# A change to a kernel

A Trainium2 kernel in Tile for eight cores. Each change is traced through the code before it is run; then its result is given, and at the end why.

## The inputs

From the reference program:

~~~python
kernel_name = 'mk_adaln_d1_jaxref_r2_bbaf8e'
~~~

The reference program's inputs, by name, type and shape, before any split over the cores:

~~~text
L0_attn_x: bfloat16 [4, 4096, 512]
L0_attn_w_in: bfloat16 [1024, 512]
L0_attn_b_in: bfloat16 [1024]
L0_attn_w_dt: bfloat16 [512, 512]
L0_attn_b_dt: bfloat16 [512]
L0_attn_A_log: bfloat16 [512, 16]
L0_attn_w_B: bfloat16 [16, 512]
L0_attn_b_B: bfloat16 [16]
L0_attn_w_C: bfloat16 [16, 512]
L0_attn_b_C: bfloat16 [16]
L0_attn_D: bfloat16 [512]
L0_attn_w_out: bfloat16 [512, 512]
L0_attn_b_out: bfloat16 [512]
L0_attn_gamma: bfloat16 [512]
L0_attn_beta: bfloat16 [512]
L0_ffn_Win: bfloat16 [512, 64]
L0_ffn_bin_: bfloat16 [64]
L0_ffn_W1: bfloat16 [64, 16]
L0_ffn_b1: bfloat16 [64, 16]
L0_ffn_W2: bfloat16 [64, 16]
L0_ffn_b2: bfloat16 [64]
L0_ffn_Wout: bfloat16 [64, 512]
L0_ffn_bout: bfloat16 [512]
L0_c: bfloat16 [4, 512]
L0_wmod: bfloat16 [512, 3072]
~~~

## The kernel

This version passes the check below. Parts that the changes do not touch are left out, as marked.

~~~python
import concourse.bass as bass
import concourse.tile as tile
from concourse import mybir
from concourse.libnrt import (
    PhysicalAddress,
    get_dma_mask_from_physical,
    logical_to_physical_core_id,
)
from contextlib import ExitStack
BF = mybir.dt.bfloat16
F32 = mybir.dt.float32
ALU = mybir.AluOpType
AF = mybir.ActivationFunctionType
PSUM = bass.MemoryType.PSUM
POOL = mybir.EngineType.Pool
SP = mybir.EngineType.SP
NOSYNC = mybir.DependencyInfo(mybir.DependencyClass.NoSync, mybir.DependencyReason.DATA)
P = 128
D = 512
KT = 4
N = 16
CH = [512, 1024, 1024, 1024, 512]
BASE = [sum(CH[:i]) for i in range(len(CH))]
NCH = len(CH)
TM = max(CH)
ENG = 8
ENGP = 16
NDA = 5
LA = 4
NC_ = 4
EPS = 1e-5
SQ = 512.0 ** -0.5
def input_shard_spec():
    ab = ("core_a", "core_b")
    return {
        "L0_attn_x": (ab, None, None),
        "L0_c": (ab, None),
        "L0_attn_w_dt": ("hbm", None),
        "L0_attn_b_dt": ("hbm",),
        "L0_attn_A_log": ("hbm", None),
        "L0_attn_D": ("hbm",),
    }
def _pick(mask, n):
    bits = [b for b in range(16) if mask >> b & 1][:n]
    assert len(bits) == n, (mask, n)
    return sum(1 << b for b in bits)
def kernel(tc, ins, outs):
# ... lines 48 to 52 left out
    with es:
        cpool = es.enter_context(tc.tile_pool(name="const", bufs=1))
        gath = [nc.dram_tensor(f"gath{c}", [8, CH[c] // 256, P, D], BF) for c in range(NCH)]
        cdram = [nc.dram_tensor(f"cdram{c}", [N, CH[c]], BF) for c in range(NCH)]
        def const(shape, dt, name):
            return cpool.tile(shape, dt, name=name)
# ... lines 59 to 88 left out
        gts = [const([65, TM // 2], BF, f"gt{i}") for i in range(2)]
        yT = [const([P, 4, CH[c] // 2], BF, f"yT{c}") for c in range(NCH)]
        hTs = [const([P, KT * TM], BF, f"hT{i}") for i in range(2)]
        carry = [const([P, N], F32, f"carry{db}") for db in range(2)]
        hT = [hTs[c % 2][:, 0 : KT * CH[c]].rearrange("p (h k t) -> p h k t", h=2, k=KT) for c in range(NCH)]
        def hcols(c, k, h):
            return hT[c][:, h, k, :] if CH[c] > 512 else hT[c][:, :, k, :]
        xpool = es.enter_context(tc.tile_pool(name="xp", bufs=4))
        lnp = es.enter_context(tc.tile_pool(name="lnp", bufs=1))
        p4 = es.enter_context(tc.tile_pool(name="p4", bufs=4))
        mm = es.enter_context(tc.tile_pool(name="mm", bufs=2, space=PSUM))
        bps = es.enter_context(tc.tile_pool(name="bps", bufs=2, space=PSUM))
        yps = es.enter_context(tc.tile_pool(name="yps", bufs=1, space=PSUM))
        def mmt(shape, dt=F32):
            if R.get("tail"):
                return pmt(shape, dt)
            return mm.tile(shape, dt, name="mm")
        R = {}
        ST = {c: {} for c in range(NCH)}
        def ln_bn(c, nt, part=None):
            st = ST[c]
            if part in (None, 0, "s"):
                st["bn"] = p4.tile([P, 4, 6], F32, name="bn")
                st["mv"] = p4.tile([P, 4, 2], F32, name="bnmv")
# ... lines 113 to 119 left out
            if part in (None, 2, "s"):
                rs = st["rs"] = p4.tile([P, 4], F32, name="rs")
                nc.gpsimd.tensor_scalar(rs[:, 0:nt], mv[:, 0:nt, 1], EPS, None, ALU.add)
                nc.gpsimd.tensor_tensor(rs[:, 0:nt], rs[:, 0:nt], nhalf[:, 0:nt], ALU.pow)
            if part in (None, 3):
                st["xn"] = lnp.tile([P, 4, D], BF, name="xn")
                for i in range(nt):
                    nc.vector.tensor_scalar(st["xn"][:, i, :], st["x"][:, i, :], mv[:, i, 0:1], st["rs"][:, i : i + 1], ALU.subtract, ALU.mult)
        def ln_act(c, nt):
            st = ST[c]
            v = {}
            def tl(n):
                if n not in v:
                    v[n] = p4.tile([P, 4], F32, name=n)
                return v[n]
            def a(i):
                def f():
                    if i == 0:
                        v["junk"] = lnp.tile([P, D], BF, name="junk")
                    nc.scalar.activation(v["junk"][:], st["x"][:, i, :], AF.Identity, accum_out=tl("sm")[:, i : i + 1])
                return f
            def b():
                nc.scalar.activation(tl("nb")[:, 0:nt], tl("sm")[:, 0:nt], AF.Identity, scale=-SQ / 512.0)
            def s(i):
                def f():
                    nc.scalar.activation(v["junk"][:], st["x"][:, i, :], AF.Square, bias=tl("nb")[:, i : i + 1], scale=SQ, accum_out=tl("ss")[:, i : i + 1])
                return f
            def r():
                rs, nm = tl("rs"), tl("nm")
                nc.gpsimd.tensor_scalar(rs[:, 0:nt], tl("ss")[:, 0:nt], EPS, None, ALU.add)
                nc.gpsimd.tensor_tensor(rs[:, 0:nt], rs[:, 0:nt], nhalf[:, 0:nt], ALU.pow)
                nc.gpsimd.tensor_tensor(nm[:, 0:nt], tl("sm")[:, 0:nt], rs[:, 0:nt], ALU.mult)
                nc.gpsimd.tensor_scalar(nm[:, 0:nt], nm[:, 0:nt], -1.0 / 512.0, None, ALU.mult)
            def n(i):
                def f():
                    if i == 0:
                        st["xn"] = lnp.tile([P, 4, D], BF, name="xn")
                    nc.scalar.activation(st["xn"][:, i, :], st["x"][:, i, :], AF.Identity, bias=tl("nm")[:, i : i + 1], scale=tl("rs")[:, i : i + 1])
                return f
            return [a(i) for i in range(nt)], b, [s(i) for i in range(nt)], r, [n(i) for i in range(nt)]
        mk = lambda name, bufs: es.enter_context(tc.tile_pool(name=name, bufs=bufs, reuse_waits="tile"))
# ... lines 161 to 163 left out
        def diag0(hn, q):
            st = ST[0]
            if q == 0:
                st["dg", hn] = pdg.tile([P, 4096], BF, name=f"dg{hn}")[:].rearrange("p (j r e) -> p j r e", j=4, e=8)
            nc.vector.tensor_tensor(
                st["dg", hn][:, q], masks[1][:], st["bt"][:, q, hn * 8 : hn * 8 + 8].unsqueeze(1).to_broadcast([P, P, 8]), ALU.mult
            )
        ENGS = {mybir.EngineType.PE, mybir.EngineType.Activation, mybir.EngineType.DVE, POOL, SP}
        rr = {"i": 0}
        def pmt(shape, dt=F32):
            rr["i"] += 1
            pool, name = ((mm, "mm"), (bps, "b"), (mm, "mm"), (bps, "b"), (yps, "y"))[rr["i"] % 5]
            return pool.tile(shape, dt, name=name)
        def mod_cols(w, off, i, eng, pt):
            for m in range(4):
                for k in range(KT):
                    nc.tensor.matmul(pt[:, m : m + 1], w[:, k, off + m * P : off + (m + 1) * P], cs[:, k : k + 1], start=(k == 0), stop=(k == KT - 1))
            eng(modT[:, i * 4 : i * 4 + 4], pt[:])
        ms = ExitStack()
        ms.enter_context(tc.manual_schedule(engines=ENGS))
        x0 = xpool.tile([P, 4, D], BF, name="x")
        nc.sync.dma_start(out=x0[:], in_=x[0, 0:512, :].rearrange("(i p) d -> p i d", p=P))
        ST[0]["x"] = x0
        with tc.tile_pool(name="setup", bufs=1) as sp:
            def stile(shape, dt, name):
                return sp.tile(shape, dt, name=name)
# ... lines 190 to 212 left out
            nc.sync.dma_start(out=wx[:], in_=g["a_w_in"][0:512, :].rearrange("(t p) d -> p t d", p=P))
            for h_ in (1, 0):
                nc.sync.dma_start(out=wmod[:, :, h_ * D : (h_ + 1) * D], in_=g["wmod"][:, h_ * D : (h_ + 1) * D].rearrange("(t p) d -> p t d", p=P))
            nc.sync.dma_start(out=wxz[:, 0:2, :], in_=g["a_w_in"][bass.ds(half * 256, 256), :].rearrange("(t p) d -> p t d", p=P))
            nc.sync.dma_start(out=wxz[:, 2:4, :], in_=g["a_w_in"][bass.ds(half * 256 + 512, 256), :].rearrange("(t p) d -> p t d", p=P))
# ... lines 218 to 251 left out
            for k in range(KT):
# ... lines 253 to 256 left out
                if k % 2 == 0:
                    nc.scalar.activation(o_, i_, AF.Identity, bias=modT[:, k : k + 1], scale=ca1[:, k : k + 1])
                else:
                    nc.vector.tensor_scalar(o_, i_, ca1[:, k : k + 1], modT[:, k : k + 1], ALU.mult, ALU.add)
            pt = pmt([P, 4])
# ... lines 262 to 267 left out
            nc.vector.tensor_tensor(bBC[:], pt[0:32, 2:3], bCb[:], ALU.add)
            nc.gpsimd.tensor_copy(bX[:], bxzb[:, 0:2])
            nc.gpsimd.tensor_copy(bZ[:], bxzb[:, 2:4])
            nc.gpsimd.tensor_scalar(bZh[:], bZ[:], 0.5, None, ALU.mult)
            nc.gpsimd.tensor_copy(Df[:], Db[:])
            for db in range(2):
                nc.gpsimd.tensor_scalar(diagD[:, db, :], ident[:], Df[:, db : db + 1], None, ALU.mult)
            ptc = pmt([32, 512])
            for k in range(KT):
                nc.tensor.matmul(ptc[:], wT[:, k, 768:800], hcols(0, k, 0), start=(k == 0), stop=(k == KT - 1))
            nc.vector.tensor_scalar(cT[:, 0:512], ptc[:], bBC[:], None, ALU.add)
            nc.gpsimd.dma_start(out=cdram[0][:, :], in_=cT[16:32, 0:512])
            def proj0(m, fn, bias, key):
                ST[0][key] = p3.tile([P, TM], BF, name=key[0])
                pt = pmt([P, 512])
                for k in range(KT):
                    nc.tensor.matmul(pt[:], wT[:, k, m * P : (m + 1) * P], hcols(0, k, 0), start=(k == 0), stop=(k == KT - 1))
                if fn is None:
                    nc.vector.tensor_scalar(ST[0][key][:, 0:512], pt[:], bias, None, ALU.add)
                else:
                    nc.scalar.activation(ST[0][key][:, 0:512], pt[:], fn, bias=bias)
            proj0(4, AF.Softplus, bDT[:, 0:1], ("dt", 0))
            pt = pmt([P, 4, N], BF)
            for j in range(4):
                nc.tensor.transpose(pt[:, j, :], cT[0:16, j:512:4], ident[0:16, 0:16])
            ST[0]["bt"] = p2.tile([P, 8, N], BF, name="bt")
            nc.vector.tensor_copy(ST[0]["bt"][:, 0:4], pt[:])
            proj0(5, AF.Softplus, bDT[:, 1:2], ("dt", 1))
            for k in range(KT):
                pt = pmt([P, D], BF)
                for t in range(4):
                    nc.tensor.transpose(pt[:, t * P : (t + 1) * P], wxz[:, t, k * P : (k + 1) * P], ident[:])
                nc.vector.tensor_copy(wT[:, k, 0:512], pt[:])
                if k < 2:
                    diag0(0, k)
            proj0(0, None, bX[:, 0:1], ("xs", 0))
            nc.vector.tensor_tensor(u0[:], ST[0]["dt", 0][:, 0:512], ST[0]["xs", 0][:, 0:512], ALU.mult)
            pt = pmt([P, 4, P], BF)
            for j in range(4):
                nc.tensor.transpose(pt[:, j, :], u0[:, j:512:4], ident[:])
            diag0(0, 2)
            ST[0]["ut", 0] = p3.tile([P, 8, P], BF, name="ut")
            nc.vector.tensor_copy(ST[0]["ut", 0][:, 0:4], pt[:])
            diag0(0, 3)
        p1 = mk("p1", 1)
        pda = mk("pda", NDA)
        p6 = mk("p6", NC_)
        ph = mk("ph", 4)
        cc = es.enter_context(
            tc.collective(
                replica_groups=[list(range(8))],
                shared_outs=[t[:] for t in yT] + [t[:] for t in hTs] + [t[:, :, :, :] for t in gath],
                sems=3 * NCH,
            )
        )
        def late_setup(lp):
            def lt(shape, dt, name):
                return lp.tile(shape, dt, name=name)
            work = []
            onesf = lt([P, P], F32, "onesf")
            onesb = lt([P, P], BF, "onesb")
            wm = {}
            sm = {}
            def c0():
                nc.gpsimd.memset(onesb[:], 1.0)
                for q in range(2):
                    nc.gpsimd.tensor_copy(masks[2][q * 64 : (q + 1) * 64, :, :], ident[q * 64 : (q + 1) * 64, q * 64 : (q + 1) * 64].unsqueeze(2).to_broadcast([64, 64, 8]))
            def c1():
                nc.gpsimd.memset(onesf[:], 1.0)
                nc.gpsimd.memset(nmean[:], -1.0 / 512.0)
                nc.gpsimd.memset(mcol[:], 1.0 / 512.0)
                nc.gpsimd.memset(mcol2[:, 0:1], -1.0 / 512.0)
                nc.gpsimd.memset(mcol2[:, 1:2], -SQ / 512.0)
                nc.gpsimd.memset(e0[:], 0.0)
                nc.gpsimd.memset(e0[0:1, :], 1.0)
                for gt in gts:
                    nc.gpsimd.memset(gt[64:65, :], 1.0)
            work.append((10, c0))
            work.append((26, c1))
            def small(name, shape, src):
                sm[name] = lt(shape, BF, name)
                nc.sync.dma_start(out=sm[name][:], in_=src)
            def ldm(i):
                wm[i] = xpool.tile([P, KT, D], BF, name="x")
                nc.sync.dma_start(out=wm[i][:], in_=g["wmod"][:, i * D : (i + 1) * D].rearrange("(t p) d -> p t d", p=P))
            def loads():
                load_own(1)
                ldm(2)
            def loads2():
                ldm(3)
                small("w1", [64, N], g["f_W1"][:, :])
                small("w2", [64, N], g["f_W2"][:, :])
                sm["wo"] = lt([P, KT, D], BF, "wo")
                nc.sync.dma_start(out=sm["wo"][:], in_=g["a_w_out"][:, :].rearrange("(t p) d -> p t d", p=P))
                small("gam", [P, 4], g["a_gamma"][:].rearrange("(t p) -> p t", p=P))
                small("bet", [P, 4], g["a_beta"][:].rearrange("(t p) -> p t", p=P))
                small("boutB", [P, D], g["a_b_out"][:].partition_broadcast(P))
                small("win", [P, KT, 64], g["f_Win"][:, :].rearrange("(t p) m -> p t m", p=P))
                small("b1b", [P, 8], g["f_b1"][:, :].flatten().rearrange("(g p) -> p g", p=P))
                small("b2b", [64, 1], g["f_b2"][:].unsqueeze(1))
                small("binb", [64, 1], g["f_bin_"][:].unsqueeze(1))
                sm["woxr"] = lt([65, D], BF, "woxr")
                nc.sync.dma_start(out=sm["woxr"][0:64, :], in_=g["f_Wout"][:, :])
                nc.sync.dma_start(out=sm["woxr"][64:65, :], in_=g["f_bout"][:].unsqueeze(0))
                load_own(0)
            work.append((-2, loads))
            work.append((-1, loads2))
            def mods(i):
                def f():
                    mod_cols(wm[i], 0, i, nc.scalar.copy, mmt([P, 4]))
                    if i < 4:
                        ldm(i + 2)
                return f
            def clamp(src, dst):
                s = lt([P, 4], F32, "cls")
                m = lt([P, 4], F32, "clm")
                nc.vector.tensor_scalar(s[:], src, 0.0, 2.0, ALU.is_ge, ALU.mult)
                nc.vector.scalar_tensor_tensor(m[:], src, -1.0, src, ALU.mult, ALU.max)
                nc.vector.tensor_scalar(m[:], m[:], 0.25, None, ALU.max)
                nc.vector.scalar_tensor_tensor(dst, s[:], -1.0, m[:], ALU.add, ALU.mult)
            def rows(col):
                dgf = lt([P, 4, P], BF, "dgf")
                pt = mmt([P, D])
                for k in range(KT):
                    nc.vector.tensor_scalar(dgf[:, k, :], ident[:], col[:, k : k + 1], None, ALU.mult)
                    nc.tensor.matmul(pt[:, k * P : (k + 1) * P], onesb[:], dgf[:, k, :], start=True, stop=True)
                return pt
            def wo_tr(k):
                def f():
                    pt = mmt([P, D])
                    for t in range(4):
                        nc.tensor.matmul(pt[:], sm["wo"][:, t, k * P : (k + 1) * P], nmean[:], start=(t == 0), stop=False)
                    for t in range(4):
                        nc.tensor.matmul(pt[:, t * P : (t + 1) * P], sm["wo"][:, t, k * P : (k + 1) * P], ident[:], start=False, stop=(t == 3))
                    nc.scalar.copy(woT[:, k, :], pt[:])
                return f
# ... lines 404 to 406 left out
            def bo():
                mu = lt([P, 1], F32, "mu")
                jk = lnp.tile([P, D], BF, name="junk")
                nc.scalar.activation(jk[:], sm["boutB"][:], AF.Identity, scale=-1.0 / 512.0, accum_out=mu[:])
                nc.scalar.activation(boutR[:], sm["boutB"][:], AF.Identity, bias=mu[:])
            work.append((29, bo))
            lv = {}
            def ga():
                gac = lt([P, 4], F32, "gac")
                clamp(modT[:, 8:12], gac[:])
                gg = lt([P, 4], F32, "gg")
                nc.vector.tensor_tensor(gg[:], gac[:], sm["gam"][:], ALU.mult)
                nc.vector.tensor_tensor(Btc[:], gac[:], sm["bet"][:], ALU.mult)
                lv["G"] = rows(gg)
            def ga2():
                nc.scalar.copy(Gm[:], lv.pop("G")[:])
# ... lines 423 to 427 left out
            def gb():
                gbc = lt([P, 4], F32, "gbc")
                clamp(modT[:, 20:24], gbc[:])
                lv["g"] = rows(gbc)
            def gb2():
                lv["w"] = lt([65, D], F32, "woxf")
                nc.vector.tensor_tensor(lv["w"][:], sm["woxr"][:], lv.pop("g")[0:65, :], ALU.mult)
                lv["t"] = rows(Btc)
            def gb3():
                woxf = lv["w"]
                nc.vector.tensor_tensor(woxf[64:65, :], woxf[64:65, :], lv.pop("t")[64:65, :], ALU.add)
                nc.scalar.copy(wox[:], woxf[:])
# ... lines 440 to 442 left out
            def wi():
                cb1 = lt([P, 4], F32, "cb1")
                nc.vector.tensor_scalar(cb1[:], modT[:, 16:20], 1.0, None, ALU.add)
                sbb = lt([P, 4], BF, "sbb")
                nc.vector.tensor_copy(sbb[:], modT[:, 12:16])
                wf = lt([P, KT, 64], F32, "wf")
                for k in range(KT):
                    nc.vector.tensor_scalar(wf[:, k, :], sm["win"][:, k, :], cb1[:, k : k + 1], None, ALU.mult)
                pt = mmt([64, 1])
                for k in range(KT):
                    nc.tensor.matmul(pt[:], sm["win"][:, k, :], sbb[:, k : k + 1], start=(k == 0), stop=(k == KT - 1))
                lv["sb"], lv["wf"] = pt, wf
            def wi2():
                wf = lv["wf"]
                nc.vector.tensor_tensor(sbias[:], lv.pop("sb")[:], sm["binb"][:], ALU.add)
                pt = mmt([P, 64])
                for k in range(KT):
                    nc.tensor.matmul(pt[:], onesf[:], wf[:, k, :], start=(k == 0), stop=(k == KT - 1))
                lv["wm"] = pt
            def wi3():
                pt, wf = lv.pop("wm"), lv["wf"]
                wm_ = lt([P, 64], F32, "wmean")
                nc.vector.tensor_scalar(wm_[:], pt[:], 1.0 / 512.0, None, ALU.mult)
                nc.vector.tensor_tensor(winc[:, :, 0:64], wf[:], wm_[:].unsqueeze(1).to_broadcast([P, KT, 64]), ALU.subtract)
                nc.vector.memset(winc[:, :, 64:65], 1.0 / 512.0)
# ... lines 468 to 471 left out
            def e12():
                m64 = ident[0:64, 0:64].unsqueeze(2).to_broadcast([64, 64, N])
                nc.gpsimd.tensor_tensor(E1[:].rearrange("m g (a i) -> m (g a) i", i=N), m64, sm["w1"][:].unsqueeze(1).to_broadcast([64, 64, N]), ALU.mult)
            def e12a():
                m64 = ident[0:64, 0:64].unsqueeze(2).to_broadcast([64, 64, N])
                E2 = lt([64, 8, P], BF, "E2")
                nc.gpsimd.tensor_tensor(E2[:].rearrange("m g (a i) -> m (g a) i", i=N), m64, sm["w2"][:].unsqueeze(1).to_broadcast([64, 64, N]), ALU.mult)
                st_e["E2"] = E2
            def e12b():
                E2 = st_e["E2"]
                pt = mmt([P, 8, 64], BF)
                for q in range(8):
                    nc.tensor.transpose(pt[:, q, :], E2[:, q, :], ident[0:64, 0:64])
                nc.scalar.copy(W2b[:], pt[:])
                nc.gpsimd.tensor_copy(b1c[:], sm["b1b"][:])
                nc.gpsimd.tensor_copy(b2c[:], sm["b2b"][:])
# ... lines 488 to 491 left out
        def arms(engines):
            for arm in tc.SwitchCoreId(engines, n=512):
                lg = arm.logical
                me = lg % 8
                base = lg - me
                node = arm.node_id_4
                def target(r, n=ENG):
                    ph = logical_to_physical_core_id(base + r, node, trn_type="TRN2")
                    pa = PhysicalAddress.from_phys(ph, node_id=node)
                    m = get_dma_mask_from_physical(int(arm) % 128, ph)
                    return dict(pid=pa.pnc, routing_id=arm.pa.rid, dma_engine_mask=_pick(m, n))
                yield me, target
        def load_own(c):
            if c >= NCH:
                return
            nt = CH[c] // 256
            t = xpool.tile([P, 4, D], BF, name="x")
            nc.sync.dma_start(
                out=t[:, 0:nt, :], in_=x[0, bass.ds(half * (CH[c] // 2) + BASE[c], CH[c] // 2), :].rearrange("(i p) d -> p i d", p=P)
            )
            ST[c]["x"] = t
        NS = 32 * NCH
        sched = {}
        def at(slot, f):
            sched.setdefault(slot, []).append(f)
        def planA12(c, o, bn=False):
# ... lines 518 to 520 left out
            if bn:
                at(o, lambda: ln_bn(c, nt, 0))
                at(o + 1, lambda: ln_bn(c, nt, 1))
                at(o + 2, lambda: ln_bn(c, nt, 2))
                at(o + 5, lambda: ln_bn(c, nt, 3))
                t0 = o + 6
            else:
                fa, fb, fsq, fr, fn = ln_act(c, nt)
                for i in range(nt):
# ... lines 530 to 533 left out
                at(o + 4, fr)
                t0 = o + 10
            def tr(k):
                def f():
                    if k == 0:
                        st["hres"] = p3.tile([P, KT * TM // 2], BF, name="hres")[:, 0 : KT * th].rearrange("p (k t) -> p k t", k=KT)
                    pt = mmt([P, th], BF)
                    for i in range(nt):
                        nc.tensor.transpose(pt[:, i * P : (i + 1) * P], st["xn"][:, i, k * P : (k + 1) * P], ident[:])
                    nc.scalar.activation(st["hres"][:, k, :], pt[:], AF.Identity, bias=modT[:, k : k + 1], scale=ca1[:, k : k + 1])
                return f
            for k in range(KT):
                at(t0 + (k if bn else 2 * (k // 2)), tr(k))
            def send():
                for me, target in arms([POOL]):
                    dst = hT[c][:, me % 2, :, :]
                    cc.remote_dma(dst, st["hres"], remote_sem=cc.sems[2 * NCH + c], **target(me ^ 1, ENGP))
                    cc.remote_dma(dst, st["hres"], remote_sem=cc.sems[2 * NCH + c], **target(me, ENGP))
                cc.wait_inc(cc.sems[2 * NCH + c], 2 * ENGP, acquire=[hT[c]])
            at(t0 + 3, send)
        def partsA3(c):
            st = ST[c]
            T = CH[c]
            J = T // P
            nh = T // 512
            def bc(h):
                def f():
                    if h == 0:
                        st["cT"] = p1.tile([32, TM], BF, name="cT")
                    cT = st["cT"]
                    pt = mmt([32, 512])
                    for k in range(KT):
                        nc.tensor.matmul(pt[:], wT[:, k, 768:800], hcols(c, k, h), start=(k == 0), stop=(k == KT - 1))
                    nc.scalar.activation(cT[:, h * 512 : (h + 1) * 512], pt[:], AF.Identity, bias=bBC[:])
                    if h == nh - 1:
                        nc.sync.dma_start(out=cdram[c][:, :], in_=cT[16:32, 0:T])
                return f
            def btr():
                pt = mmt([P, J, N], BF)
                for j in range(J):
                    nc.tensor.transpose(pt[:, j, :], st["cT"][0:16, j:T:J], ident[0:16, 0:16])
                bt = p2.tile([P, 8, N], BF, name="bt")
                st["btp"] = pt
                st["bt"] = bt
            def btr2():
                nc.scalar.copy(st["bt"][:, 0:J], st.pop("btp")[:])
            def proj(m, h):
                db, kind = m % 2, m // 2
                key = (("xs", "zs", "dt")[kind], db)
                def f():
                    if h == 0:
                        st[key] = p3.tile([P, TM], BF, name=key[0])
                    pt = mmt([P, 512])
                    for k in range(KT):
                        nc.tensor.matmul(pt[:], wT[:, k, m * P : (m + 1) * P], hcols(c, k, h), start=(k == 0), stop=(k == KT - 1))
                    fn = (AF.Identity, AF.Silu, AF.Softplus)[kind]
                    return nc.scalar.activation(st[key][:, h * 512 : (h + 1) * 512], pt[:], fn, bias=(bX, bZ, bDT)[kind][:, db : db + 1])
                return f
            def dtx(db):
                def f():
                    u = p1.tile([P, TM], BF, name="u")
                    nc.vector.tensor_tensor(u[:, 0:T], st["dt", db][:, 0:T], st["xs", db][:, 0:T], ALU.mult)
                    st["u"] = u
                def f2():
                    u = st["u"]
                    pt = mmt([P, J, P], BF)
                    for j in range(J):
                        nc.tensor.transpose(pt[:, j, :], u[:, j:T:J], ident[:])
                    ut = p3.tile([P, 8, P], BF, name="ut")
                    nc.scalar.copy(ut[:, 0:J], pt[:])
                    st["ut", db] = ut
                return f, f2
            def diag(hn, q):
                def f():
                    if q == 0:
                        st["dg", hn] = pdg.tile([P, 4096], BF, name=f"dg{hn}")[:].rearrange("p (j r e) -> p j r e", j=J, e=8)
                    jj = J // 4
                    rg = P * 512 // T
                    (nc.gpsimd if hn == 1 and q < 2 and c > 1 else nc.vector).tensor_tensor(
                        st["dg", hn][:, q * jj : (q + 1) * jj],
                        masks[T // 512][:].unsqueeze(1).to_broadcast([P, jj, rg, 8]),
                        st["bt"][:, q * jj : (q + 1) * jj, hn * 8 : hn * 8 + 8].unsqueeze(2).to_broadcast([P, jj, rg, 8]),
                        ALU.mult,
                    )
                return f
            return bc, (btr, btr2), proj, dtx, diag, nh
        hold = {"on": False, "q": []}
        def emit_exp(f):
            if hold["on"]:
                hold["q"].append(f)
            else:
                f()
        def planA3(c, o):
            bc, btr, proj, dtx, diag, nh = partsA3(c)
            for h in range(nh):
                at(o + (14 if c == 1 else 16) + 2 * h, bc(h))
            for f in btr:
                at(o + (17 if c == 1 else 20), f)
            for h in range(nh):
                at(o + 17 + 2 * h, proj(0, h))
                at(o + 20 + h, proj(1, h))
            def on():
                hold["on"] = True
            def off():
                hold["on"] = False
                for f in hold["q"]:
                    f()
                hold["q"].clear()
            def group(ms_, first):
                grp = [proj(m, h) for m in ms_ for h in range(nh)]
                at(first, on)
                for i, f in enumerate(grp):
                    at(first + (i + 1) // 2, f)
                at(first + len(grp) // 2, off)
            if c == 1:
                group((4, 5), o + 22)
            else:
                group((4, 5) if c + 1 < NCH else (4, 5, 2, 3), o + 23)
            if c + 1 < NCH:
                group((2, 3), o + (40 if c == 1 else 35))
            for db in range(2):
                f1, f2 = dtx(db)
                at(o + 26 + 2 * db, f1)
                at(o + 27 + 2 * db, f2)
            for q in range(4):
                at(o + 25 + q, diag(0, q))
                at(o + 32 + (2 * q if q < 2 and c > 1 else q), diag(1, q))
        STEADY = dict(
            w=9, mn=7, pre=(9, 11, 13, 15), r1=16, d1=18, x1=(19, 20, 21, 22), s0=25, s0b=28, sT=29,
            ffn=(30, 30, 31, 31, 32, 32, 33, 33), g=34, fin=(37, 38, 39, 40), send=41, out=(46, 47, 48, 49),
        )
        FIRST = dict(STEADY, pre=(11, 13))
        LAST3 = dict(
            w=8, mn=6, pre=(8, 9, 11, 13), r1=14, d1=15, x1=(16, 17, 18, 19), s0=20, s0b=22, sT=23,
            ffn=(24, 24, 25, 25, 26, 26, 27, 27), g=28, fin=(29, 30, 31, 32), send=33, out=(38, 39, 40, 41),
        )
        LAST2 = dict(
            w=7, mn=4, pre=(8, 9, 10, 11), r1=12, d1=13, x1=(14, 14, 15, 15), s0=16, s0b=19, sT=20,
            ffn=(20, 20, 21, 21, 22, 22, 23, 23), g=24, fin=(25, 26, 27, 28), send=None,
        )
        TAIL = dict(
            w=0, mn=-2, pre=(1, 2), r1=4, d1=5, x1=(6, 7, 8, 9), s0=10, s0b=12, sT=13,
            ffn=(14, 14, 15, 15, 16, 16, 17, 17), g=18, fin=(19, 20),
        )
        def planC(c, o, S, tail=False):
            st = ST[c]
            th = CH[c] // 2
            nt = th // P
            def wait():
                cc.wait_inc(cc.sems[c], 2 * ENGP, acquire=[yT[c][:]], block_collective=True)
            at(o + S["w"], wait)
            def means():
                pt = mmt([P, 4, 2])
                for i in range(nt):
                    for k in range(KT):
                        nc.tensor.matmul(pt[:, i, :], st["hres"][:, k, i * P : (i + 1) * P], mcol2[:], start=(k == 0), stop=(k == KT - 1))
                st["mn"] = p4.tile([P, 4, 2], F32, name="mn1")
                nc.scalar.copy(st["mn"][:, 0:nt], pt[:, 0:nt])
            at(o + S["mn"], means)
            def pre(i):
                def f():
                    if i == 0:
                        st["yG"] = R["pc"].tile([P, 4, D], BF, name="yG")
                        st["ss"] = p4.tile([P, 4], F32, name="ss2")
                    pt = mmt([P, D])
                    nc.tensor.matmul(pt[:], e0[:], boutR[:], start=True, stop=False)
                    for k in range(KT):
                        nc.tensor.matmul(pt[:, k * P : (k + 1) * P], st["hres"][:, k, i * P : (i + 1) * P], ident[:], start=False, stop=False)
                    for k in range(KT):
                        nc.tensor.matmul(pt[:], yT[c][:, k, i * P : (i + 1) * P], woT[:, k, :], start=False, stop=(k == KT - 1))
                    junk = lnp.tile([P, D], BF, name="junk")
                    ac = dict(scale=SQ, accum_out=st["ss"][:, i : i + 1])
                    if tail:
                        st["pre", i] = pt
                        nc.scalar.activation(junk[:], pt[:], AF.Square, bias=st["mn"][:, i, 1:2], **ac)
                    else:
                        nc.scalar.activation(st["yG"][:, i, :], pt[:], AF.Identity, bias=st["mn"][:, i, 0:1])
                        nc.scalar.activation(junk[:], st["yG"][:, i, :], AF.Square, **ac)
                def f2():
                    if tail:
                        nc.vector.scalar_tensor_tensor(st["yG"][:, i, :], st.pop(("pre", i))[:], st["mn"][:, i, 0:1], Gm[:], ALU.add, ALU.mult)
                    else:
                        nc.vector.tensor_tensor(st["yG"][:, i, :], st["yG"][:, i, :], Gm[:], ALU.mult)
                return f, f2
            for i in range(nt):
                f1, f2 = pre(i)
                at(o + S["pre"][i], f1)
                at(o + S["pre"][i] + (1 if tail else 2), f2)
            def r1():
                rs = p4.tile([P, 4], F32, name="rs1")
                nc.gpsimd.tensor_scalar(rs[:, 0:nt], st["ss"][:, 0:nt], EPS, None, ALU.add)
                nc.gpsimd.tensor_tensor(rs[:, 0:nt], rs[:, 0:nt], nhalf[:, 0:nt], ALU.pow)
                st["rs1"] = rs
            def d1():
                st["dg1"] = R["pc"].tile([P, 4, P], BF, name="dg1")
                for i in range(nt):
                    nc.scalar.activation(st["dg1"][:, i, :], ident[:], AF.Identity, scale=st["rs1"][:, i : i + 1])
            at(o + S["r1"], r1)
            at(o + S["d1"], d1)
            def x1(k):
                def f():
                    if k == 0:
                        st["x1T"] = R["pc"].tile([P, KT, TM // 2], BF, name="x1T")
                        st["sq"] = R["pc"].tile([P, KT, TM // 2], BF, name="sq")
                    pt = mmt([P, th])
                    for i in range(nt):
                        ob = pt[:, i * P : (i + 1) * P]
                        nc.tensor.matmul(ob, st["yG"][:, i, k * P : (k + 1) * P], st["dg1"][:, i, :], start=True, stop=False)
                        nc.tensor.matmul(ob, st["x"][:, i, k * P : (k + 1) * P], ident[:], start=False, stop=True)
                    nc.scalar.activation(st["x1T"][:, k, 0:th], pt[:], AF.Identity, bias=Btc[:, k : k + 1])
                    if tail:
                        nc.vector.tensor_tensor(st["sq"][:, k, 0:th], st["x1T"][:, k, 0:th], st["x1T"][:, k, 0:th], ALU.mult)
                    else:
                        nc.scalar.activation(st["sq"][:, k, 0:th], pt[:], AF.Square, bias=Btc[:, k : k + 1])
                return f
            for k in range(KT):
                at(o + S["x1"][k], x1(k))
            def s0a():
                pt = mmt([P, 4, 66])
                for i in range(nt):
                    for k in range(KT):
                        nc.tensor.matmul(pt[:, i, 0:65], st["x1T"][:, k, i * P : (i + 1) * P], winc[:, k, :], start=(k == 0), stop=(k == KT - 1))
                    for k in range(KT):
                        nc.tensor.matmul(pt[:, i, 65:66], st["sq"][:, k, i * P : (i + 1) * P], mcol[:], start=(k == 0), stop=(k == KT - 1))
                st["ps"] = pt
            def s0a2():
                pt = st.pop("ps")
                s = R["pc"].tile([P, 4, 64], BF, name="s0")
                mv = p4.tile([P, 4, 2], F32, name="mv")
                if tail:
                    nc.vector.tensor_copy(mv[:, 0:nt], pt[:, 0:nt, 64:66])
                    nc.scalar.copy(s[:, 0:nt], pt[:, 0:nt, 0:64])
                else:
                    nc.scalar.copy(mv[:, 0:nt], pt[:, 0:nt, 64:66])
                    nc.scalar.copy(s[:, 0:nt], pt[:, 0:nt, 0:64])
                rs = p4.tile([P, 4], F32, name="rs2")
                ve = nc.vector if tail else nc.gpsimd
                ve.tensor_tensor(rs[:, 0:nt], mv[:, 0:nt, 0], mv[:, 0:nt, 0], ALU.mult)
                ve.tensor_tensor(rs[:, 0:nt], mv[:, 0:nt, 1], rs[:, 0:nt], ALU.subtract)
                ve.tensor_scalar(rs[:, 0:nt], rs[:, 0:nt], 0.0, EPS, ALU.max, ALU.add)
                nc.gpsimd.tensor_tensor(rs[:, 0:nt], rs[:, 0:nt], nhalf[:, 0:nt], ALU.pow)
                st["s0"], st["rs2"] = s, rs
            def s0b():
                st["dg2"] = R["pc"].tile([P, 4, P], BF, name="dg2")
                for i in range(nt):
                    nc.vector.tensor_scalar(st["dg2"][:, i, :], ident[:], st["rs2"][:, i : i + 1], None, ALU.mult)
            def sT():
                pt = mmt([64, th])
                for i in range(nt):
                    nc.tensor.matmul(pt[:, i * P : (i + 1) * P], st["s0"][:, i, :], st["dg2"][:, i, :], start=True, stop=True)
                st["s"] = R["pc"].tile([64, TM // 2], BF, name="s")
                nc.scalar.activation(st["s"][:, 0:th], pt[:], AF.Identity, bias=sbias[:])
            at(o + S["s0"], s0a)
            at(o + S["s0"], s0a2)
            at(o + S["s0b"], s0b)
            at(o + S["sT"], sT)
            def ffn(q):
                def f():
                    if q == 0:
                        st["rl", 0] = R["pc"].tile([P, KT, TM // 2], BF, name="x1T")
                        st["rl", 1] = R["pc"].tile([P, KT, TM // 2], BF, name="sq")
                    pt = mmt([P, th])
                    nc.tensor.matmul(pt[:], E1[:, q, :], st["s"][:, 0:th], start=True, stop=True)
                    if tail and q % 2:
                        nc.vector.tensor_scalar(st["rl", q // 4][:, q % 4, 0:th], pt[:], b1c[:, q : q + 1], 0.0, ALU.add, ALU.max)
                    else:
                        nc.scalar.activation(st["rl", q // 4][:, q % 4, 0:th], pt[:], AF.Relu, bias=b1c[:, q : q + 1])
                return f
            for q in range(8):
                at(o + S["ffn"][q], ffn(q))
            def gacc():
                pt = mmt([64, th])
                for q in range(8):
                    nc.tensor.matmul(pt[:], W2b[:, q, :], st["rl", q // 4][:, q % 4, 0:th], start=(q == 0), stop=(q == 7))
                nc.scalar.activation(gts[c % 2][0:64, 0:th], pt[:], AF.Identity, bias=b2c[:])
            at(o + S["g"], gacc)
            def fin(i):
                def f():
                    if i == 0:
                        st["o"] = R["pc"].tile([P, 4, D], BF, name="x1T")
                    pt = mmt([P, D])
                    nc.tensor.matmul(pt[:], st["dg1"][:, i, :], st["yG"][:, i, :], start=True, stop=False)
                    nc.tensor.matmul(pt[:], ident[:], st["x"][:, i, :], start=False, stop=False)
                    nc.tensor.matmul(pt[:], gts[c % 2][:, i * P : (i + 1) * P], wox[:], start=False, stop=True)
                    if tail and i % 2 == 0:
                        nc.vector.tensor_copy(st["o"][:, i, :], pt[:])
                    else:
                        nc.scalar.copy(st["o"][:, i, :], pt[:])
                    if tail:
                        send(i, i + 1, cc.sems[NCH + c] if i == 0 else cc.sems[2 * NCH])
                return f
            def gsend():
                sem = cc.sems[NCH + c]
                for me, target in arms([POOL]):
                    cc.remote_dma(gath[c][me, :, :, :].rearrange("i p d -> p i d"), st["o"][:, 0:nt, :], remote_sem=sem, **target(0))
            def piece(b_):
                def f():
                    for me, target in arms([POOL, SP]):
                        if me == 0:
                            if b_ == 0:
                                cc.wait_inc(cc.sems[NCH + c], 8 * ENG, acquire=[gath[c][:, :, :, :]])
                            nc.sync.dma_start(
                                out=out[b_, BASE[c] : BASE[c] + CH[c], :].rearrange("t d -> (t d)"),
                                in_=gath[c][2 * b_ : 2 * b_ + 2, :, :, :].rearrange("h i p d -> (h i p d)"),
                            )
                return f
            def send(i0=0, i1=nt, sem=None):
                sem = sem or cc.sems[NCH + c]
                for me, target in arms([POOL, SP]):
                    cc.remote_dma(gath[c][me, i0:i1, :, :].rearrange("i p d -> p i d"), st["o"][:, i0:i1, :], remote_sem=sem, **target(0))
                    if me == 0:
                        cc.wait_inc(sem, 8 * ENG, acquire=[gath[c][:, :, :, :]])
                        for h_ in range(2):
                            t0 = BASE[c] + h_ * th + i0 * P
                            nc.sync.dma_start(
                                out=out[:, t0 : t0 + P, :].rearrange("b t d -> b (t d)"),
                                in_=gath[c][h_::2, i0, :, :].rearrange("b p d -> b (p d)"),
                            )
            for i in range(nt):
                at(o + S["fin"][i], fin(i))
            if S.get("send"):
                at(o + S["send"], gsend)
                for b_ in range(4):
                    at(o + S["out"][b_], piece(b_))
            return [gsend] + [piece(b_) for b_ in range(4)]
        steps = [(c, db, n) for c in range(NCH) for db in range(2) for n in range(N)]
        def emit_b(s):
            if s >= NS:
                return
            c, db, n = steps[s]
            st, T = ST[c], CH[c]
            J, G = T // P, T // 512
            RG = P // G
            bt = bps.tile([P, TM], F32, name="b")
            dg = st["dg", n // 8]
            for e in range(TM // T):
                for j in range(J):
                    for q in range(G):
                        nc.tensor.matmul(
                            bt[:, e * T + q * 512 + j : e * T + q * 512 + 512 : J],
                            st["ut", db][q * RG : (q + 1) * RG, j, :],
                            dg[q * RG : (q + 1) * RG, j, :, (n + e) % 8],
                            start=True,
                            stop=True,
                        )
                R["b", s + e] = bt[:, e * T : (e + 1) * T]
        def next_b(s):
            if s + 1 < NS and CH[steps[s + 1][0]] == TM:
                emit_b(s + 1)
            elif s + 1 < NS and steps[s + 1][1:] == (0, 0):
                emit_b(s + 1)
            if s % 2 == 0 and s + 2 < NS and CH[steps[s + 2][0]] < TM and steps[s + 2][1:] != (0, 0):
                emit_b(s + 2)
        def exp_of(s):
            def f():
                c, db, n = steps[s]
                dA = pda.tile([P, TM], F32, name="dA")
                nc.scalar.activation(dA[:, 0 : CH[c]], ST[c]["dt", db][:, 0 : CH[c]], AF.Exp, scale=negA[:, db, n : n + 1])
                R["dA", s] = dA
            return f
        def emit_c(k):
            if k >= NS // 2:
                return
            c, db, n = steps[2 * k]
            T = CH[c]
            cv = p6.tile([P, 2 * TM], BF, name="C")[:, 0 : 2 * T].rearrange("p (e t) -> p e t", e=2)
            nc.sync.dma_start(out=cv, in_=cdram[c][n : n + 2, :].partition_broadcast(P))
            R["C", k] = cv
        def emit_scan(s):
            c, db, n = steps[s]
            T = CH[c]
            k = s // 2
            if s % 2 == 0:
                R["h", k] = ph.tile([P, 2 * TM], BF, name="h")[:, 0 : 2 * T].rearrange("p (e t) -> p e t", e=2)
            h = R["h", k]
            nc.vector.tensor_tensor_scan(
                h[:, n % 2, :], R.pop(("dA", s))[:, 0:T], R.pop(("b", s)), carry[db][:, n : n + 1] if c else 0.0, ALU.mult, ALU.add
            )
            if s % 2 == 1:
                if c < NCH - 1:
                    nc.gpsimd.tensor_copy(carry[db][:, n - 1 : n + 1], h[:, :, T - 1])
                (nc.vector if s == NS - 1 else nc.gpsimd).tensor_tensor(h, h, R.pop(("C", k)), ALU.mult)
        def emit_y(k):
            if k < 0 or k >= NS // 2:
                return
            c, db, n = steps[2 * k]
            st, T = ST[c], CH[c]
            nh = T // 512
            if n == 0:
                R["y"] = yps.tile([P, TM], F32, name="y")
                for hh in range(nh):
                    nc.tensor.matmul(R["y"][:, hh * 512 : (hh + 1) * 512], diagD[:, db, :], st["xs", db][:, hh * 512 : (hh + 1) * 512], start=True, stop=False)
            h = R.pop(("h", k))
            for e in range(2):
                for hh in range(nh):
                    nc.tensor.matmul(
                        R["y"][:, hh * 512 : (hh + 1) * 512], ident[:], h[:, e, hh * 512 : (hh + 1) * 512], start=False, stop=(n == N - 2 and e == 1)
                    )
        def emit_yz(k):
            if k < 0 or k >= NS // 2 or steps[2 * k][2] != N - 2:
                return
            c, db, n = steps[2 * k]
            st, T = ST[c], CH[c]
            th = T // 2
            if db == 0:
                st["yz"] = [p1.tile([P, TM], BF, name=f"yz{hh}")[:, 0:T].rearrange("p (e t) -> p e t", e=2) for hh in range(2)]
            for hh in range(2):
                nc.vector.tensor_tensor(st["yz"][hh][:, db, :], R["y"][:, hh * th : (hh + 1) * th], st["zs", db][:, hh * th : (hh + 1) * th], ALU.mult)
        def exchange(c):
            def f():
                st = ST[c]
                for me, target in arms([POOL]):
                    hf = me % 2
                    dst = yT[c][:, 2 * hf : 2 * hf + 2, :]
                    cc.remote_dma(dst, st["yz"][1 - hf], remote_sem=cc.sems[c], **target(me ^ 1, ENGP))
                    cc.remote_dma(dst, st["yz"][hf], remote_sem=cc.sems[c], **target(me, ENGP))
            return f
        def slot(s):
            next_b(s)
            if s + LA < NS:
                emit_exp(exp_of(s + LA))
            if s % 2 == 0:
                emit_c(s // 2 + NC_ - 1)
            if s < NS:
                emit_scan(s)
            if s % 2 == 1:
                emit_y(s // 2 - 2)
            else:
                emit_yz(s // 2 - 3)
            for f in sched.pop(s, ()):
                f()
        bc, btr, proj, dtx, diag, nh = partsA3(0)
        zt = {}
        def z_pre(db):
            def f():
                zh = p1.tile([P, 512], BF, name=f"yz0")
                th_ = p1.tile([P, 512], BF, name=f"yz1")
                pt = mmt([P, 512])
                for k in range(KT):
                    nc.tensor.matmul(pt[:], wT[:, k, (2 + db) * P : (3 + db) * P], hcols(0, k, 0), start=(k == 0), stop=(k == KT - 1))
                nc.scalar.activation(zh[:], pt[:], AF.Identity, bias=bZh[:, db : db + 1], scale=0.5)
                nc.scalar.activation(th_[:], pt[:], AF.Tanh, bias=bZh[:, db : db + 1], scale=0.5)
                zt[db] = (zh, th_)
            def f2():
                zh, th_ = zt[db]
                st = ST[0]
                st["zs", db] = p3.tile([P, TM], BF, name="zs")
                nc.vector.scalar_tensor_tensor(st["zs", db][:, 0:512], th_[:], 1.0, zh[:], ALU.add, ALU.mult)
            return f, f2
        with tc.tile_pool(name="late", bufs=1, reuse_waits="tile") as lp:
            ls = late_setup(lp)
            for sl, f in ls:
                if sl == -2:
                    f()
            for k in range(NC_ - 1):
                emit_c(k)
            for sl, f in ls:
                if sl == -1:
                    f()
                elif sl >= 0:
                    at(sl, f)
            ST[0]["hres"] = p3.tile([P, KT * TM // 2], BF, name="hres")[:, 0 : KT * 256].rearrange("p (k t) -> p k t", k=KT)
            nc.sync.dma_start(out=ST[0]["hres"], in_=hT[0][:, bass.ds(half, 1), :, :].rearrange("p o k t -> p (o k) t"))
            at(12, lambda: load_own(2))
            for q in range(4):
                at(1 + q, lambda q=q: diag0(1, q))
            def xs1():
                proj(1, 0)()
            at(3, xs1)
            u1 = dtx(1)
            at(9, u1[0])
            at(10, u1[1])
            for s in range(LA):
                exp_of(s)()
            emit_b(0)
            for db in range(2):
                f1, f2 = z_pre(db)
                at(4 + 8 * db, f1)
                at(6 + 8 * db, f2)
            planA12(1, 0, bn=True)
            def plan(c):
                o = 32 * c
                at(o + (5 if c + 1 < NCH else 4), exchange(c - 1))
                at(o + 8, lambda c=c: load_own(c + 2))
                if c + 1 < NCH:
                    planA12(c + 1, o)
                    planA3(c + 1, o)
                    planC(c - 1, o, {1: FIRST, NCH - 2: LAST3}.get(c, STEADY))
                else:
                    R["out3"] = planC(c - 1, o, LAST2)
            planA3(1, 0)
            for s in range(32):
                slot(s)
            plan(1)
            for s in range(32, 42):
                slot(s)
        R["pc"] = es.enter_context(tc.tile_pool(name="pc", bufs=1, reuse_waits="tile"))
        for s in range(42, 64):
            slot(s)
        for c in range(2, NCH):
            plan(c)
            for s in range(32 * c, 32 * c + 32):
                slot(s)
        ms.close()
        o = NS
        for k in range(NS // 2 - 2, NS // 2):
            emit_y(k)
            emit_yz(k)
        exchange(NCH - 1)()
        for f in R["out3"]:
            f()
        R["tail"] = True
        planC(NCH - 1, o, TAIL, tail=True)
        for s in sorted(sched):
            for f in sched[s]:
                f()
~~~

## The check

Each version is built for the chip and then run in the instruction-level simulator with its race detector on. The run must end, and the outputs must be finite and agree with the reference within bounds. A version can fail by a data race, a semaphore race, a deadlock, NaN or inf, wrong values, a read of memory that it has not written, or a refusal by the build. The simulator fills memory that was never written with NaN and refuses most reads of bytes that still belong to an earlier tile. Tile gives a tile its slot at its first write; tiles of one tag take their slots in the order in which the code first writes them, while other ready work may be reordered; a deadlock over slots is found when the kernel is built. The race detector takes semaphore waits and drains, with what follows from them, as order. Queue order serves between TensorE's matmuls and transposes, except in the row-tile case below; on another engine it does not order a compute instruction's write after an earlier compute instruction's read, whatever the distance. It also counts as data races, when nothing orders them, two engines on one PSUM bank and 32-partition quadrant, reads included; two matmuls from different row tiles of one tiling mode into one bank and quadrant; and two Pool instructions in which different Q7 cores both read or both write the same 16 partitions, the cores being counted from each operand's start partition. A wait on an engine's compute instruction covers its earlier compute instructions. Most reads of SBUF or PSUM bytes last written under another tensor's name are refused, padding included.

## Change 1, to the kernel above

~~~diff
--- before.py
+++ after.py
@@ -317,7 +317,7 @@
             tc.collective(
                 replica_groups=[list(range(8))],
                 shared_outs=[t[:] for t in yT] + [t[:] for t in hTs] + [t[:, :, :, :] for t in gath],
-                sems=3 * NCH,
+                sems=3 * NCH + 1,
             )
         )
         def late_setup(lp):
@@ -625,13 +625,13 @@
                 f()
         def planA3(c, o):
             bc, btr, proj, dtx, diag, nh = partsA3(c)
+            first = 14 if c == 1 else 16
             for h in range(nh):
-                at(o + (14 if c == 1 else 16) + 2 * h, bc(h))
+                at(o + first + h * (2 if c == 1 else 1), bc(h))
+                at(o + (17 if c == 1 else 18) + h, proj(0, h))
+                at(o + (19 if c == 1 else 20) + h, proj(1, h))
             for f in btr:
-                at(o + (17 if c == 1 else 20), f)
-            for h in range(nh):
-                at(o + 17 + 2 * h, proj(0, h))
-                at(o + 20 + h, proj(1, h))
+                at(o + (17 if c == 1 else 22), f)
             def on():
                 hold["on"] = True
             def off():
@@ -643,29 +643,29 @@
                 grp = [proj(m, h) for m in ms_ for h in range(nh)]
                 at(first, on)
                 for i, f in enumerate(grp):
-                    at(first + (i + 1) // 2, f)
-                at(first + len(grp) // 2, off)
+                    at(first + i, f)
+                at(first + len(grp) - 1, off)
             if c == 1:
                 group((4, 5), o + 22)
             else:
-                group((4, 5) if c + 1 < NCH else (4, 5, 2, 3), o + 23)
+                group((4, 5) if c + 1 < NCH else (4, 5, 2, 3), o + 24)
             if c + 1 < NCH:
                 group((2, 3), o + (40 if c == 1 else 35))
             for db in range(2):
                 f1, f2 = dtx(db)
-                at(o + 26 + 2 * db, f1)
-                at(o + 27 + 2 * db, f2)
+                at(o + (26 if c == 1 else 27) + 2 * db, f1)
+                at(o + (27 if c == 1 else 28) + 2 * db, f2)
             for q in range(4):
                 at(o + 25 + q, diag(0, q))
                 at(o + 32 + (2 * q if q < 2 and c > 1 else q), diag(1, q))
         STEADY = dict(
-            w=9, mn=7, pre=(9, 11, 13, 15), r1=16, d1=18, x1=(19, 20, 21, 22), s0=25, s0b=28, sT=29,
-            ffn=(30, 30, 31, 31, 32, 32, 33, 33), g=34, fin=(37, 38, 39, 40), send=41, out=(46, 47, 48, 49),
+            w=9, mn=7, pre=(9, 11, 13, 15), r1=16, d1=18, x1=(19, 20, 21, 22), s0=23, s0b=26, sT=28,
+            ffn=(29, 29, 30, 30, 31, 31, 32, 32), g=33, fin=(39, 40, 42, 44), send=45, out=(50, 51, 52, 53),
         )
         FIRST = dict(STEADY, pre=(11, 13))
         LAST3 = dict(
-            w=8, mn=6, pre=(8, 9, 11, 13), r1=14, d1=15, x1=(16, 17, 18, 19), s0=20, s0b=22, sT=23,
-            ffn=(24, 24, 25, 25, 26, 26, 27, 27), g=28, fin=(29, 30, 31, 32), send=33, out=(38, 39, 40, 41),
+            w=9, mn=7, pre=(9, 11, 13, 14), r1=15, d1=16, x1=(17, 18, 19, 20), s0=21, s0b=23, sT=24,
+            ffn=(25, 25, 26, 26, 27, 27, 28, 28), g=29, fin=(30, 31, 32, 33), send=34, out=(38, 39, 40, 41),
         )
         LAST2 = dict(
             w=7, mn=4, pre=(8, 9, 10, 11), r1=12, d1=13, x1=(14, 14, 15, 15), s0=16, s0b=19, sT=20,
@@ -846,8 +846,8 @@
                         for h_ in range(2):
                             t0 = BASE[c] + h_ * th + i0 * P
                             nc.sync.dma_start(
-                                out=out[:, t0 : t0 + P, :].rearrange("b t d -> b (t d)"),
-                                in_=gath[c][h_::2, i0, :, :].rearrange("b p d -> b (p d)"),
+                                out=out[:, t0 : t0 + (i1 - i0) * P, :].rearrange("b t d -> b (t d)"),
+                                in_=gath[c][h_::2, i0:i1, :, :].rearrange("b i p d -> b (i p d)"),
                             )
             for i in range(nt):
                 at(o + S["fin"][i], fin(i))
@@ -855,7 +855,7 @@
                 at(o + S["send"], gsend)
                 for b_ in range(4):
                     at(o + S["out"][b_], piece(b_))
-            return [gsend] + [piece(b_) for b_ in range(4)]
+            return send
         steps = [(c, db, n) for c in range(NCH) for db in range(2) for n in range(N)]
         def emit_b(s):
             if s >= NS:
@@ -1020,7 +1020,9 @@
                     planA3(c + 1, o)
                     planC(c - 1, o, {1: FIRST, NCH - 2: LAST3}.get(c, STEADY))
                 else:
-                    R["out3"] = planC(c - 1, o, LAST2)
+                    half_ = planC(c - 1, o, LAST2)
+                    at(o + 27, lambda: half_(0, 2))
+                    R["out3"] = lambda: half_(2, 4, cc.sems[3 * NCH])
             planA3(1, 0)
             for s in range(32):
                 slot(s)
@@ -1040,8 +1042,7 @@
             emit_y(k)
             emit_yz(k)
         exchange(NCH - 1)()
-        for f in R["out3"]:
-            f()
+        R["out3"]()
         R["tail"] = True
         planC(NCH - 1, o, TAIL, tail=True)
         for s in sorted(sched):
~~~

### Trace

1. The diff, hunk by hunk.
   - `sems=3 * NCH + 1`: 16 collective semaphores, new index 15.
   - `planA3`, first part: slots of `bc`, `proj(0,h)`, `proj(1,h)` and `btr`; tags `cT`, `xs`, `bt`, PSUM from `mmt`.
   - `group`: one projection per slot, `off` at `first + len(grp) - 1`; group start 24 for c > 1; `dtx` one slot later for c > 1.
   - `STEADY` (and `FIRST` through it) and `LAST3`: new offsets for `s0` to `out`, and for `w`, `mn`, `pre`; tags `yG`, `dg1`, `x1T`, `sq`, `s0`, `dg2`, `s` in pool `pc`.
   - `send`: the output copy spans `(i1 - i0) * P` rows.
   - `planC` returns `send`; `plan(4)` sends chunk 3 in two halves, the second on `cc.sems[3 * NCH]`.

2. Semaphores. NCH = 5. Exchanges use 0..4, gathers 5..9, hidden-state sends 11..14, and the second tail piece uses `cc.sems[2 * NCH]` = 10. `cc.sems[3 * NCH]` = 15 is in range of 16 and has no other user. Each half of chunk 3 gets one transfer from each of eight cores, and `cc.wait_inc(sem, 8 * ENG, ...)` waits for 64, on 8 and on 15 separately. No increment of one half can meet the other's wait.

3. Shapes of the widened output copy. For chunk 3, th = 512 and nt = 4. With i0 = 0, i1 = 2: `out[:, t0 : t0 + 256, :]` gives [4, 131072]; `gath[3][h_::2, 0:2]` is [4, 2, 128, 512], flattened to [4, 131072]. With i0 = 2, t0 rises by 256. The tail's one-tile calls give 128 rows as before. `half_(0, 2)` is appended to o + 27 = 155, after `fin(0)` at 153 and `fin(1)` at 154, so its source rows are written under `st["o"]`. `half_` is local to one `plan` call. This place closes.

4. Does the new `planA3` read anything too early? Chunk 1, o = 0: the hidden-state send's wait is in slot 9, `bc` in 14 and 16, `proj(0,*)` in 17 and 18, `btr` in 17, `proj(1,*)` in 19 and 20, group (4,5) in 22..25, `dtx` in 26..29. Chunk 2, o = 32: `send` offset 13, `bc` 16 and 17, `proj(0,*)` 18 and 19, `proj(1,*)` 20 and 21, `btr` 22, `diag(0,0)` 25, group 24..27, `dtx` 27..30. `emit_b` for the chunk's first step comes at offset 31, after `ut` at 28. `emit_c` for it comes at offset 26, after the `cdram` write at 17. Each writer is ahead of its reader. The buffer counts of `p2`, `p3` and `pdg` are in lines left out and are not guessed at.

5. Can the held exponentials starve a scan? In a group of four starting at `first`, `on` acts after that slot's `emit_exp`, so slots first+1 to first+3 are held. For first = 24 these are dA 29, 30 and 31. `off` runs at the end of slot 27, and `emit_scan` needs dA 29 in slot 29. `NDA` = 5 covers the order. Slot 28 asks for dA 32, which reads the new `dt`; the last `dt` projection is in 27. For group (2,3) of chunk 1 at 40..43, dA 45, 46 and 47 are released in 43. This closes with two slots to spare.

6. Now the `planC` offsets against pool `pc`, opened as `name="pc", bufs=1, reuse_waits="tile"`. Every tag there has one slot, so chunk c's `yG` must be fully read before chunk c+1's first write.
   - Plan 1, chunk 0, o = 32, `FIRST`, nt = 2: `fin` in 71 and 72.
   - Plan 2, chunk 1, o = 64, `STEADY`, nt = 4: `pre(0)` in 73, after 72. `fin` in 103, 104, 106 and 108.
   - Plan 3, chunk 2, o = 96, `LAST3` because NCH - 2 = 3: `pre` in 105, 107, 109 and 110.
   
   In the old tables chunk 1's `fin(3)` stood in 64 + 40 = 104, and `LAST3` put `pre(0)` in 96 + 8 = 104, appended later to the same list. The old read came first. Now `pre(0)` of chunk 2 is in 105, ahead of `fin(2)` (106) and `fin(3)` (108) of chunk 1.

7. Does that overlap touch the same slot? `pre(0)` runs `st["yG"] = R["pc"].tile([P, 4, D], BF, name="yG")`, and its first write is `nc.scalar.activation(st["yG"][:, i, :], pt[:], AF.Identity, ...)`. `fin(3)` of chunk 1 reads `st["dg1"][:, i, :], st["yG"][:, i, :]` with st = ST[1], the old tile. The tag is the same and bufs is 1, so ScalarE's write at 105 must wait for the old tile's release, which depends on TensorE's matmul at 108.

8. Could TensorE reach that matmul anyway, or the scheduler move it? `tc.manual_schedule(engines=ENGS)` lists all five engines and is closed only after the slot loops, so each engine keeps code order. At 105 `pre(0)` takes one of the two `mm` slots; its reader is the blocked activation. At 106 `fin(2)` takes the other; its reader is `nc.scalar.copy(st["o"][:, i, :], pt[:])`, behind the blocked activation on ScalarE. `tc.manual_schedule` keeps ScalarE in code order here, so the copy cannot pass. At 107 `pre(1)` needs an `mm` slot again, and neither comes free. TensorE stops there, before `fin(3)` at 108. ScalarE waits for TensorE and TensorE waits for ScalarE. The old `yG` cannot be released ahead of a reader that stands behind this point.

9. The other `pc` tags, briefly. `o` of chunk 1 (tag `x1T`) is last read by `gsend` in 109; chunk 2's `x1T` begins in 113. `dg1` is last read in 108 and rewritten in 112. `sq`, `s0`, `dg2` and `s` are finished by 97, where `gacc` runs. `gts[1]` is rewritten for chunk 3 only at 152. Only `yG` crosses. From plan 3 to plan 4, `fin` ends in 129 and `pre` begins in 136.

10. Forecast. The semaphore, the output copy and the projection slots hold on the printed lines. The `yG` crossing at slots 105 to 108 does not depend on timing: one buffer, a later tile written before the earlier one's last two reads, in fixed program order. The build should find a cycle over slots, ahead of any value or race check.

Verdict before the run: it deadlocks (chance of passing: 4 in 100).

### Result

The version deadlocked.

~~~text
concourse.bass_interp.DeadlockException: Deadlock detected!
Tile yG_10968 (needed by I-10981, InstActivation from kernel.py::710) is waiting for a slot of tag 'yG' (without tag= or offset=, a tile's tag is its name) of pool 'pc' (bufs=1); all of that tag's slots are held by yG_6869.
Tile mm_11012 (needed by I-11013, InstMatmult from kernel.py::542) is waiting for a slot of tag 'mm' (without tag= or offset=, a tile's tag is its name) of pool 'mm' (bufs=2); all of that tag's slots are held by mm_10970, mm_11006.
Tile C_12694 (needed by I-12695, InstDMACopy from kernel.py::900) is waiting for a slot of tag 'C' (without tag= or offset=, a tile's tag is its name) of pool 'p6' (bufs=4); all of that tag's slots are held by C_10843, C_10932, C_11002, C_11079.
If the tiles on a line above must be live at the same time, raise bufs= for their tag or give some of them another tag.
Core 0, ins I-10982, InstActivation from kernel.py::711 deadlocked waiting for instruction I-10981, InstActivation from kernel.py::710 to complete in instruction I-10982
Core 0, ins I-11001, InstActivation from kernel.py::891 deadlocked waiting for instruction I-10982, InstActivation from kernel.py::711 to start in instruction I-11001
Core 0, ins I-11010, InstTensorCopy from kernel.py::821 deadlocked waiting for instruction I-11001, InstActivation from kernel.py::891 to start in instruction I-11010
Core 0, ins I-11014, InstMatmult from kernel.py::542 deadlocked waiting for instruction I-11013, InstMatmult from kernel.py::542 to start in instruction I-11014
Core 0, ins I-11015, InstActivation from kernel.py::543 deadlocked waiting for instruction I-11013, InstMatmult from kernel.py::542 to complete in instruction I-11015
Core 0, ins I-11015, InstActivation from kernel.py::543 deadlocked waiting for instruction I-11014, InstMatmult from kernel.py::542 to complete in instruction I-11015
[cut]
~~~

## Trying a fix

Steps 6 to 8 found it: yG_10968 waits at line 710 on yG_6869, chunk 1's tile. One correction to step 8: mm_11012 at line 542 belongs to the `tr(0)` transpose in slot 106, ahead of `pre(1)`. The fault is in `STEADY`'s `fin`. The message is cut.

~~~diff
--- before.py
+++ after.py
@@ -661,5 +661,5 @@
         STEADY = dict(
             w=9, mn=7, pre=(9, 11, 13, 15), r1=16, d1=18, x1=(19, 20, 21, 22), s0=23, s0b=26, sT=28,
-            ffn=(29, 29, 30, 30, 31, 31, 32, 32), g=33, fin=(39, 40, 42, 44), send=45, out=(50, 51, 52, 53),
+            ffn=(29, 29, 30, 30, 31, 31, 32, 32), g=33, fin=(38, 39, 40, 41), send=45, out=(50, 51, 52, 53),
         )
         FIRST = dict(STEADY, pre=(11, 13))
~~~

Chunk 1's `fin` moves to slots 102 to 105. Slot 105 also holds chunk 2's `pre(0)`, but plan 2 appended `fin(3)` first, so the last yG read precedes the new write. `gacc` at 97 still precedes, and `gsend` at 109 follows and stays before the x1T rewrite at 113. Chunk 0's `fin` falls in 70 and 71, before chunk 4's load at 72. The remaining risk is a race or another slot cycle hidden so far, chiefly around the split send. Chance of passing: 86 in 100.

The patched version passed the check.

The run confirms that a `fin` ending in slot 105, ahead of `pre(0)` in the same list, removes the cycle over slots; the patched version was not run on a chip. The patch cures the fault. It gives up the wider spacing of `fin`, and moves chunk 0's two `fin` slots one earlier through `FIRST`. A later `pre` in `LAST3` was another place to mend it, which no run here tried. The hunks passed together, so none is proven alone.

## Why change 1 failed

The deciding rule comes from the pool's `bufs=1`, the check and the message: a tag with one slot admits a later tile only after every reader of the earlier one, and `tc.manual_schedule(engines=ENGS)` keeps each engine in code order. That order alone would only make ScalarE wait. The loop closes because both `mm` slots are then held by `pre(0)` and `fin(2)`, whose ScalarE readers stand at or behind the blocked write, so TensorE cannot get past `tr(0)` to `fin(3)`.

Before the change, `fin(3)` of chunk 1 and `pre(0)` of chunk 2 shared slot 104, with `fin(3)` appended first. The patched version restores that order in slot 105.

On a chip. The build stops while the instructions are being ordered, so no program exists and nothing reaches a chip.

The trace in hindsight. Steps 6 to 8 decided it: one `yG` slot, and a first write placed ahead of the old tile's last two reads.

Step 8 is false in "At 107 `pre(1)` needs an `mm` slot again" as the place where TensorE stops, as the try says: `planA12(4, 96)` has t0 = 106, so `tr(0)` asks first. The cycle is unchanged.

Step 1's list of moved offsets leaves out `r1`, `d1` and `x1` of `LAST3`, which moved too, and it is false in counting `out` of `LAST3`, which stays (38, 39, 40, 41). Step 4 left the buffer counts of `p2`, `p3` and `pdg` open. The deadlock message does not settle them, but the pass of the patched version shows that they suffice for its order. No second fault showed.

To carry over. When slot offsets move in a hand-ordered schedule, compare, for each tag, the last reader of a tile with the first writer of the later tile that needs its slot (with one buffer, the next tile), using absolute slots from both tables. Then list every PSUM taker between them, in append order within a slot.
